# A change to a kernel

A Trainium2 kernel in raw Bass. Each change is traced through the code before it is run; then its result is given, and at the end why.

## The kernel

This version passes the check below. Parts that the changes do not touch are left out, as marked.

~~~python
from contextlib import ExitStack
from functools import partial
import numpy as np
import concourse.bass as bass
from concourse import mybir
ALU = mybir.AluOpType
ACT = mybir.ActivationFunctionType
AX_X = mybir.AxisListType.X
F32 = mybir.dt.float32
F32R = mybir.dt.float32r
I32 = mybir.dt.int32
P = 128
# ... lines 13 to 15 left out
QUARTERS = 4
RAW_SLOTS = 8
Q, K, V, O, G, F = range(6)
def adaln_attention_ffn(nc, x, ids_expert, ids_lora, w_cond, w_qkv, q_w, q_b, k_w, k_b, w_out,
                        w_base, b_base, lora_a, lora_b, w_ffn, b_ffn, ffn_a, ffn_b, gate_w, gate_b, out):
    B, S, D = x.shape
    E = w_cond.shape[0]
    KC = D // P
    NT = B * S // P
    PAIRS = NT // 2
    HEADS = 32
    DH = D // HEADS
    QO = D // QUARTERS
    OB = QO // P
    RANK = lora_a.shape[1]
    N_LORA = lora_a.shape[0]
    MAXR = ffn_a.shape[0]
    NG = gate_w.shape[0]
    AG = MAXR + NG
    R2 = 2 * RANK
    FCH = (D + AG) // 3
# ... lines 37 to 42 stand in the diff
    SCALE = float(DH) ** -0.5
    SLOPES = [float(np.float32(1.0) / np.float32(2.0) ** np.float32((h + 1) * 8.0 / HEADS)) for h in range(HEADS)]
    x_rows = x.rearrange("b s d -> (b s) d").rearrange("(t p) d -> t p d", p=P)
    out_rows = out.rearrange("b s d -> (b s) d").rearrange("(t p) d -> t p d", p=P)
    wc_rows = w_cond.rearrange("e (q ob p) i -> q ob e p i", q=QUARTERS, p=P)
    w_rows = {Q: w_qkv[0:D, :], K: w_qkv[D:2 * D, :], V: w_qkv[2 * D:3 * D, :], O: w_out, G: w_ffn}
    base_cols = w_base.rearrange("(k p) (i n) -> i p k n", p=P, n=P)
    lora_b_rows = lora_b.rearrange("n (o p) r -> n p o r", p=P)
    ffn_b_rows = ffn_b.rearrange("(o p) r -> p o r", p=P)
    def dram(name, chunked):
        return nc.dram_tensor(name, (NT, P, KC, P) if chunked else (NT, P, D), F32).ap()
    xT_d = dram("xT_d", True)
    cT_d = dram("cT_d", True)
    tr_d = {Q: dram("qT_d", True), K: dram("kT_d", True), V: dram("attT_d", True),
            O: dram("x1T_d", True)}
    g_d = nc.dram_tensor("g_d", (NT, R2, 2, FW), F32).ap()
    b_d = nc.dram_tensor("b_d", (FW,), F32).ap()
    act_src = {Q: cT_d, K: cT_d, V: cT_d, O: tr_d[V], F: tr_d[O]}
    with ExitStack() as ctx:
        def sb(name, shape, dt=F32, scope=ctx):
            return scope.enter_context(nc.sbuf_tensor(name, shape, dt))
# ... lines 64 to 67 left out
        ident = sb("ident", [P, P])
        ids_sb = sb("ids_sb", [1, 2 * B], I32)
# ... lines 70 to 75 left out
        seq_mask = sb("seq_mask", [R2, P])
# ... lines 77 to 83 left out
        x_st = sb("x_st", [P, 2, KC, 2, 2, S], F32R, cond)
        wc_raw = sb("wc_raw", [P, RAW_SLOTS, D], F32, cond)
        c_low = sb("c_low", [S, 2, 2, QO], F32, cond)
        cT_sb = sb("cT_sb", [P, 2, OB, P], F32, cond)
# ... lines 88 to 95 left out
        la_T = sb("la_T", [P, KC, R2])
        u_seq = sb("u_seq", [R2, P])
        u_st = sb("u_st", [P, P], F32R)
# ... lines 99 to 106 left out
        w_hi = {Q: w0_hi, K: w1_hi, V: w0_hi, O: w1_hi, G: wg_hi, F: w1_hi}
        w_lo = {Q: w0_lo, K: w1_lo, V: w0_lo, O: w1_lo, G: wg_lo, F: w1_lo}
        act_raw = sb("act_raw", [P, 2, KC, P])
# ... lines 110 to 113 left out
        aux = sb("aux", [P, 2, D], F32, until_o)
        tr_sb = sb("tr_sb", [P, 2, KC, P], F32, until_o)
        until_o.close()
        g_out = sb("g_out", [P, 2, FW], F32R)
        bias_row = sb("bias_row", [P, FW])
        over_tr = sb("over_tr", [P, 4 * D - 3 * FW])
# ... lines 120 to 122 left out
        rel = sb("rel", [P, S], F32, attn)
        smax = sb("smax", [P, HEADS], F32, attn)
# ... lines 125 to 135 stand in the diff
        q_in, k_in = (aux[:, n, :].rearrange("p (k n) -> p k n", k=KC) for n in range(2))
        v_nat = tr_sb[:, 0, :, :].rearrange("p k n -> p (k n)")
# ... lines 138 to 144 left out
        xps = [bank(f"xps{n}") for n in range(4)]
        acc3 = [acc[0], acc[1], wps[0]]
# ... lines 147 to 153 left out
        xT_loaded, xs_hi_ready, xs_lo_ready, c_low_ready, c_summed, c_ready, cpair_done, c_turned, cT_ready, cT_stored = (
# ... lines 155 to 158 left out
        act_loaded, act_hi_ready, act_lo_ready = (sem2(n) for n in ("act_loaded", "act_hi_ready", "act_lo_ready"))
        acc_done = [sem2(f"acc_done{c}_") for c in range(3)]
        acc_free = [sem(f"acc_free{c}") for c in range(3)]
        stats_step, var_ready, std_ready = (sem(n) for n in ("stats_step", "var_ready", "std_ready"))
        nat_ready, turned, tr_ready, tr_stored = (sem2(n) for n in ("nat_ready", "turned", "tr_ready", "tr_stored"))
# ... lines 164 to 169 left out
        mask_ready, bb_in, wb_loaded, bias_cleared, bias_add_in, bias_step, bias_col_ready, bias_stored, bias_row_in = (
# ... lines 171 to 173 left out
        ident_r_ready, comb_hi, g_stored = (sem(n) for n in ("ident_r_ready", "comb_hi", "g_stored"))
        la_turned, la_ready = (sem(n) for n in ("la_turned", "la_ready"))
        u_done, u_masked, u_step, u_ready = (sem(n) for n in ("u_done", "u_masked", "u_step", "u_ready"))
        fb_turned, fb_hi_ready, fb_lo_ready = (sem(n) for n in ("fb_turned", "fb_hi_ready", "fb_lo_ready"))
# ... lines 178 to 186 left out
        def over_tiles(eng, main, tail):
            def pair(j):
                main(2 * j + 1, j, 1)
                tail(2 * j, j, 0)
                main(2 * j + 2, j + 1, 0)
                tail(2 * j + 1, j, 1)
            main(0, 0, 0)
            with eng.Fori(0, PAIRS - 2) as j:
                pair(j)
            pair(PAIRS - 2)
            main(NT - 1, PAIRS - 1, 1)
            tail(NT - 2, PAIRS - 1, 0)
        def over_quarters(blocks, tiles, last_tail):
            for q in range(QUARTERS):
                blocks(q, 0)
                if q > 0:
                    last_tail(q - 1)
                blocks(q, 1)
                tiles(q)
            last_tail(QUARTERS - 1)
# ... lines 207 to 239 left out
        def over_last(eng, main, tail):
            def pair(j):
                main(2 * j + 1, j, 1)
                tail(2 * j, j, 0)
                main(2 * j + 2, j + 1, 0)
                tail(2 * j + 1, j, 1)
            main(0, 0, 0)
# ... lines 247 to 249 left out
            main(NT - 1, PAIRS - 1, 1)
            tail(NT - 2, PAIRS - 1, 0)
            tail(NT - 1, PAIRS - 1, 1)
        def uses(p, i):
# ... lines 254 to 263 stand in the diff
            return xps[2:4] if p == Q and b % 2 else wps
        def nothing(*_):
            pass
        def loads(p, b):
            if p < O:
                return KC * (p - 1) + b + 1
            return KC * (p - 1) + 4 * (b + 1) if p == O else KC * (p + 2) + b + 1
        block = ctx.enter_context(nc.Block())
        @block.sync
        def _(sp):
            start(sp, from_one_sp)
            sp.dma_start(ids_sb[0:1, 0:B], ids_expert.rearrange("(a n) -> a n", a=1)).then_inc(ids_in, 16)
            sp.dma_start(ids_sb[0:1, B:2 * B], ids_lora.rearrange("(a n) -> a n", a=1)).then_inc(ids_in, 16)
# ... lines 277 to 279 left out
            def load_block(q, m, s):
                if q == QUARTERS:
                    sp.dma_start(wc_raw[:, s, :], w_rows[Q][s * P:(s + 1) * P, :]).then_inc(wc_loaded[s], 16)
                else:
                    sp.dma_start(wc_raw[:, s, :], wc_rows[q, s % OB, (RAW_SLOTS * m + s) // OB, :, :]).then_inc(wc_loaded[s], 16)
# ... lines 285 to 288 left out
            def load_x(t, u):
                sp.dma_start(x_in[:, u, :, :].rearrange("p k n -> p (k n)"),
                             x_rows[bass.ds(t, 1), :, :].rearrange("a p d -> p (a d)")).then_inc(x_loaded[u], 16)
            def load_xT(q, t, i, u):
                sp.wait_ge(xs_lo_ready[u], PAIRS * q + i)
# ... lines 294 to 303 stand in the diff
                    if q == 0:
                        if not last:
# ... lines 306 to 309 left out
                        sp.dma_start(xT_d[bass.ds(t, 1), :, :, :].rearrange("a p k n -> p (a k n)"),
                                     x_tr[:, u, :, :].rearrange("p k n -> p (k n)")).then_inc(xT_stored[u], 16)
                    elif not last:
# ... lines 313 to 326 stand in the diff
                        sp.wait_ge(wc_turned[banks(s)[1]], turns(q, 0, s) + 1)
                        load_block(q, 1, s)
            def load_w(p, b):
                if not (p == K and isinstance(b, int) and b == 0):
                    sp.wait_ge(w_turned[1], blocks(p, b))
                if isinstance(b, int) and b == KC:
                    sp.dma_start(w_raw[0:MAXR, :], ffn_a).then_inc(w_loaded, 16)
                    sp.dma_start(w_raw[MAXR:AG, :], gate_w).then_inc(w_loaded, 16)
                elif p == O:
                    for g in range(4):
                        src = w_out.rearrange("n (c g d) -> n g c d", g=4, d=DH)[bass.ds(b * P, P), g, :, :]
                        sp.dma_start(w_raw[:, g * KC * DH:(g + 1) * KC * DH].rearrange("p (c d) -> p c d", d=DH), src).then_inc(w_loaded, 16)
                else:
                    sp.dma_start(w_raw[:, :], w_rows[p][bass.ds(b * P, P), :]).then_inc(w_loaded, 16)
            def load_act(p, t, i, u):
                sp.wait_ge(act_lo_ready[u], uses(p, i))
                if p == F and not (isinstance(t, int) and t < 2):
                    sp.wait_ge(u_done, t - 1)
# ... lines 345 to 361 stand in the diff
                sp.dma_start(act_raw[:, u, :, :].rearrange("p k n -> p (k n)"),
                             act_src[p][bass.ds(t, 1), :, :, :].rearrange("a p k n -> p (a k n)")).then_inc(act_loaded[u], 16)
            def load_lora(t, i, u):
                adapters = [sp.value_load(ids_sb[0:1, bass.ds(B + 2 * t + s, 1)], min_val=0, max_val=N_LORA - 1) for s in range(2)]
                if not (isinstance(t, int) and t == 0):
                    sp.wait_ge(la_turned, t)
# ... lines 368 to 377 stand in the diff
                if b:
                    sp.wait_ge(bias_step, 3 * b - 2)
                if b == KC:
                    sp.dma_start(w_raw[0:MAXR, :], ffn_a).then_inc(wb_loaded, 16)
# ... lines 382 to 392 stand in the diff
                sp.dma_start(bias_row[:, :], b_d.partition_broadcast(P)).then_inc(bias_row_in, 16)
                for w in range(2):
                    sp.dma_start(ffn_b_nat[:, :, w * MAXR:(w + 1) * MAXR], ffn_b_rows).then_inc(fb_loaded[w], 16)
            def load_qk(t, i, u):
                if not (isinstance(t, int) and t == 0):
                    sp.wait_ge(scores_done, 4 * t)
                sp.wait_ge(tr_stored[u], 16 * (uses(K, i) + 1) + 1)
                for n, (src, loaded) in enumerate(((tr_d[Q], q_loaded), (tr_d[K], k_loaded))):
                    sp.dma_start(aux[:, n, :], src[bass.ds(t, 1), :, :, :].rearrange("a p k n -> p (a k n)")).then_inc(loaded, 16)
            def main(p, t, i, u):
# ... lines 403 to 406 left out
                if p == V:
                    if isinstance(t, int) and t == 0:
                        for w in range(2):
                            sp.wait_ge(tr_stored[w], 16 * uses(K, 0) + 1)
                    load_qk(t, i, u)
                if p == O:
                    if isinstance(t, int) and t == 0:
                        sp.wait_ge(scores_done, 4 * NT)
                    sp.wait_ge(acc_free[1], NT * O + t)
                    sp.dma_start(aux[:, u, :], x_rows[bass.ds(t, 1), :, :].rearrange("a p d -> p (a d)")).then_inc(res_loaded[u], 16)
            def main_combine(t, i, u):
                if t + 2 < GT:
                    load_act(G, t + 2, i + 1, u)
                else:
                    load_act(F, u, 0, u)
                if t == 0:
                    for w in range(2):
                        sp.wait_ge(turned[w], uses(V, PAIRS) + 1)
                    sp.dma_start(bb_row[:, :], b_base.partition_broadcast(P)).then_inc(bb_in, 16)
                    sp.wait_ge(bias_cleared, 2)
                    with nc.allow_non_contiguous_dma(reason="biases by column"):
                        sp.dma_start(bias_add[:, 0:KC], b_ffn.rearrange("(k p) -> p k", p=P)).then_inc(bias_add_in, 16)
                        sp.dma_start(bias_add[MAXR:AG, KC:KC + 1], gate_b.rearrange("(p k) -> p k", k=1)).then_inc(bias_add_in, 16)
# ... lines 430 to 442 stand in the diff
                    load_act(F, t + 2, i + 1, u)
                if not (isinstance(t, int) and t == NT - 1):
                    load_lora(t + 1, i + u, 1 - u)
            def prep(p, b):
                if not (isinstance(b, int) and b >= KC - 1):
                    load_w(p + 1, b + 1)
                elif p == O:
                    if b == KC - 1:
                        load_w(G, KC)
                else:
                    load_w(p + 2, 0)
            def tail(p, t, i, u):
                sp.wait_ge(tr_ready[u], uses(p, i) + 2)
                sp.dma_start(tr_d[p][bass.ds(t, 1), :, :, :].rearrange("a p k n -> p (a k n)"),
                               tr_sb[:, 1 if p == V else u, :, :].rearrange("p k n -> p (k n)")).then_inc(tr_stored[u], 16)
            def tail_last(t, i, u):
                sp.wait_ge(acc_free[2], GT + t + 2)
                sp.dma_start(out_rows[bass.ds(t, 1), :, :].rearrange("a p d -> p (a d)"), nat[:, u, :]).then_inc(out_stored[u], 16)
            for s in range(RAW_SLOTS):
# ... lines 462 to 477 stand in the diff
                sp.wait_ge(tr_stored[u], 16 * PAIRS * 4 + 1)
                sp.wait_ge(xT_stored[u], 16 * PAIRS)
        @block.tensor
        def _(pe):
# ... lines 482 to 508 left out
            def tiles(q):
                def main(t, j, u):
# ... lines 511 to 531 left out
            for w in range(2):
                pe.wait_ge(cT_ready[w], QUARTERS * PAIRS + 1)
            def turn_w(p, b):
                rows = AG if isinstance(b, int) and b == KC else P
                extra = 16 if rows == AG else 0
                if p == Q:
                    pe.wait_ge(wc_loaded[b], 16 * (2 * QUARTERS + 1))
                else:
                    pe.wait_ge(w_loaded, 16 * loads(p, b) + extra)
                raw = wc_raw[:, b, :] if p == Q else w_raw[0:rows, :]
                for h in range(2):
                    if p != Q:
# ... lines 544 to 546 left out
                    for k in range(4):
                        last = nc.tensor.transpose(w_banks(p, b)[h][:, k * P:k * P + rows],
                                                   raw[:, (4 * h + k) * P:(4 * h + k + 1) * P], ident[0:rows, 0:rows])
                    last.then_inc(w_turned[h], 1)
            def lora_a_in(t):
# ... lines 552 to 573 stand in the diff
                for r in range(2):
# ... lines 575 to 584 stand in the diff
                    return
                half, chunks = step // 4, (2 * (step % 4), 2 * (step % 4) + 1)
                if step == 0:
                    pe.wait_ge(q_loaded, 16 * t + 16)
                    pe.wait_ge(k_loaded, 16 * t + 16)
                    if isinstance(t, int) and t == 0:
                        for w in range(2):
                            pe.wait_ge(tr_ready[w], uses(V, 0) + 1)
                    else:
                        pe.wait_ge(scores_biased, 4 * t + 1)
                if step == 4 and not (isinstance(t, int) and t == 0):
                    pe.wait_ge(tr_ready[1 - u], uses(V, i + u) + 1)
# ... lines 597 to 626 left out
            def main(p, t, i, u):
                pe.wait_ge(act_hi_ready[u], uses(p, i) + 1)
                pe.wait_ge(act_lo_ready[u], uses(p, i) + 1)
                for c in range(2):
                    pe.wait_ge(acc_free[c], NT * p + t + 1)
                    between = nothing
                    if p == V and not (isinstance(t, int) and t == 0):
                        between = partial((score, turn_early)[c], t - 1, i + u - 1, 1 - u)
                    if p == O and isinstance(t, int) and t == 0:
                        between = partial((score, turn_early)[c], NT - 1, PAIRS - 1, 1)
                    products(p, u, c, acc[c][:, :], slice(c * 512, (c + 1) * 512), True, between).then_inc(acc_done[c][u], 1)
            def main_combine(t, i, u):
                pe.wait_ge(act_hi_ready[u], uses(G, i) + 1)
# ... lines 640 to 655 stand in the diff
                for c in range(3):
                    pe.wait_ge(acc_free[c], (tiles_before(F) if c < 2 else GT) + t + 1)
                    products(F, u, c, acc3[c][:, 0:FCH], slice(c * FCH, (c + 1) * FCH), True)
                    if c == 0:
                        pe.wait_ge(u_ready, t + 1)
# ... lines 661 to 667 stand in the diff
                        if not (isinstance(t, int) and t == NT - 1):
                            turn_a(t + 1)
# ... lines 670 to 685 stand in the diff
                if p == V:
                    pe.wait_ge(v_spread, t + 1)
                    pe.wait_ge(tr_ready[1 - u], uses(V, i + u) + 1)
                    def weigh_v(g):
                        pe.wait_ge(pT_ready[g % 2], 2 * t + g // 2 + 2)
                        for n in range(4):
                            hp = 4 * g + n
                            for s in range(2):
                                col = hp // 2 % 4 * P + s * S
                                last = nc.tensor.matmul(xps[2 + hp // 8][S * (hp % 2):S * (hp % 2) + S, col:col + S],
# ... lines 696 to 708 left out
                pe.wait_ge(tr_ready[u], uses(p, i) + 1)
# ... lines 710 to 712 left out
            for b in range(KC):
                turn_w(Q, b)
            over_phases(pe, before, main, prep, tail, nothing)
            before(G)
            over_combine(pe, main_combine, tail)
            before_last()
            over_last(pe, main_last, nothing)
        @block.scalar
        def _(act):
            start(act, from_one_act)
            act.wait_ge(consts_ready, 1)
            def copy_c(q, t, j, u):
# ... lines 725 to 730 stand in the diff
                        act.wait_ge(cpair_done[w], PAIRS * q)
                for s in range(RAW_SLOTS):
                    for h, b in enumerate(banks(s)):
                        act.wait_ge(wc_turned[b], turns(q, m, s) + 1)
                        nc.scalar.activation(wc[:, 4 * m + s // OB, 4 * h:4 * h + 4, 0, s % OB * P:(s % OB + 1) * P],
                                             xps[b][:, :].rearrange("p (k n) -> p k n", k=4), ACT.Copy).then_inc(wc_hi_ready[b], 1)
            def tiles(q):
                def copy_x(t, i, u):
# ... lines 739 to 742 left out
                    nc.scalar.activation(x_tr[:, u, 0:4, :].rearrange("p k n -> p (k n)"), xps[2][:, :], ACT.Copy).then_inc(x_copied_a, 1)
                def split_hi(q, t, i, u):
# ... lines 745 to 750 left out
                    if not (q == 0 and isinstance(t, int) and t < 2):
                        act.wait_ge(cpair_done[u], PAIRS * q + i)
                    nc.scalar.activation(x_st[:, u, :, :, 0, :], x_tr[:, u, :, :].rearrange("p k (s n) -> p k s n", s=2),
                                         ACT.Copy).then_inc(xs_hi_ready[u], 1)
                def main(t, j, u):
                    if not (isinstance(t, int) and t == NT - 1):
                        split_hi(q, t + 1, j + u, 1 - u)
                    elif q < QUARTERS - 1:
                        split_hi(q + 1, 0, 0, 0)
                    for s in range(2):
                        if s:
                            act.wait_ge(cpair_done[u], PAIRS * q + j + 1)
                        else:
                            act.wait_ge(cfirst_done, NT * q + t + 1)
                        if not (q == 0 and isinstance(t, int) and t == 0):
                            act.wait_ge(c_summed[s], NT * q + t)
# ... lines 767 to 773 stand in the diff
                if p == Q and b == 0:
                    for w in range(2):
                        act.wait_ge(cpair_done[w], PAIRS * QUARTERS)
                if isinstance(b, int) and b == 0 and p >= 1:
                    for w in range(2):
                        act.wait_ge(acc_done[1][w], uses(p - 1, 0))
                for h in range(2):
                    act.wait_ge(w_turned[h], blocks(p, b) + 1)
                    cols = slice(0, AG) if last_block else bass.ds(off + b * P, P)
# ... lines 783 to 789 stand in the diff
            def copy_a(t):
# ... lines 791 to 797 stand in the diff
                    act.wait_ge(pT_used[g % 2], (2 * t if g % 2 == 0 else t) + 2)
                elif g == 0:
# ... lines 800 to 802 left out
                nc.scalar.activation(pT_sb[:, g % 2, :, :].rearrange("p a n -> p (a n)"), xps[g % 2][:, :], ACT.Copy).then_inc(pT_ready[g % 2], 1)
            def exponentials(t):
                for g in range(4):
                    act.wait_ge(shifted, 4 * t + g + 1)
                    part = scores[:, 8 * g:8 * g + 8, :]
                    nc.scalar.activation(part, part, ACT.Exp).then_inc(exp_ready, 1)
            def main(p, t, i, u):
# ... lines 810 to 821 left out
                if p in (Q, K):
                    act.wait_ge(var_ready, NT * p + t + 1)
                    nc.scalar.activation(std_rstd[:, 0:1], mean_var[:, 1:2], ACT.Sqrt, bias=eps_col[:, 0:1]).then_inc(std_ready, 1)
            def main_combine(t, i, u):
                if t + 1 < GT:
                    split_act(G, t + 1, i + u, 1 - u)
                else:
                    split_act(F, 0, 0, 0)
# ... lines 830 to 847 stand in the diff
                    copy_a(t + 1)
                act.wait_ge(gate_step, 6 * t + 2)
                nc.scalar.activation(gate[:, 2, :], gate[:, 1, :], ACT.Exp).then_inc(gate_exp, 1)
                act.wait_ge(aT_done, t + 1)
                act.wait_ge(acc_free[2], GT + t + 1)
                nc.scalar.activation(aT_st[:, :], wps[1][:, 0:P], ACT.Copy).then_inc(aT_ready, 1)
            def prep(p, b):
                split_w(p + 1, b)
            def tail(p, t, i, u):
# ... lines 857 to 860 left out
                if p == V:
                    act.wait_ge(tr_stored[1 - u], 16 * uses(p, i + u) + 1)
                else:
                    act.wait_ge(tr_stored[u], 16 * uses(p, i) + 1)
# ... lines 865 to 872 left out
                last.then_inc(tr_ready[u], 1)
            def mid(p, t, i, u):
# ... lines 875 to 883 left out
                for s in range(2):
                    pairs = v_bd[:, s, :, :].rearrange("p (g m) d -> p g m d", g=4)
                    for two in range(2):
                        last = nc.scalar.activation(pairs[two * S:(two + 1) * S, :, :, two * DH:(two + 1) * DH],
# ... lines 888 to 894 stand in the diff
            for b in range(KC):
                split_w(Q, b)
            over_phases(act, nothing, main, prep, tail, mid)
            over_combine(act, main_combine, tail)
            before_last()
            over_last(act, main_last, nothing)
        @block.vector
        def _(dve):
            start(dve, from_one_dve)
            dve.wait_ge(cols_in, 64)
            nc.vector.tensor_scalar(ln_cols[:, 0:2, :], ln_cols[:, 0:2, :], SCALE, None, ALU.mult).then_inc(cols_scaled, 1)
            def copy_blocks(q, m):
                for s in range(RAW_SLOTS):
                    for h, b in enumerate(banks(s)):
                        dve.wait_ge(wc_hi_ready[b], turns(q, m, s) + 1)
                        hi, lo = (wc[:, 4 * m + s // OB, 4 * h:4 * h + 4, a, s % OB * P:(s % OB + 1) * P] for a in range(2))
                        nc.vector.tensor_tensor(lo, xps[b][:, :].rearrange("p (k n) -> p k n", k=4),
                                                hi.bitcast(F32), ALU.subtract).then_inc(wc_lo_ready[b], 1)
            def tiles(q):
# ... lines 914 to 927 left out
                def main(t, j, u):
# ... lines 929 to 957 left out
            def bias_max(t, g):
                n, part = 4 * t + g, scores[:, 8 * g:8 * g + 8, :]
# ... lines 960 to 963 left out
            def normalize(t, g):
                n, part = 4 * t + g, scores[:, 8 * g:8 * g + 8, :]
# ... lines 966 to 986 left out
            def main(p, t, i, u):
# ... lines 988 to 1013 left out
                if p == O:
                    dve.wait_ge(turned[u], uses(p, i) + 1)
                    if isinstance(t, int) and t == 0:
                        dve.wait_ge(turned[1], uses(O, 0) + 1)
                    dve.wait_ge(res_loaded[u], 16 * i + 16)
                    for c in range(2):
                        dve.wait_ge(acc_done[c][u], uses(p, i) + 1)
                        part = (slice(None), u, slice(c * 512, (c + 1) * 512))
                        nc.vector.tensor_tensor(nat[part], acc[c][:, :], aux[part], ALU.add).then_inc(acc_free[c], 1)
            def base_bias(b):
                n = AG if b == KC else P
                dve.wait_ge(wb_loaded, 16 * (b + 1) + (16 if b == KC else 0))
                nc.vector.tensor_tensor(nat[0:n, 0, :], w_raw[0:n, :], bb_row[0:n, :], ALU.mult).then_inc(bias_step, 1)
# ... lines 1027 to 1030 left out
            def main_combine(t, i, u):
                if t == 0:
                    for w in range(2):
                        dve.wait_ge(turned[w], uses(V, PAIRS) + 1)
                    nc.vector.tensor_copy(ident_r[:, :], ident[:, :]).then_inc(ident_r_ready, 1)
                    nc.vector.memset(bias_col[:, :], 0.0).then_inc(bias_cleared, 1)
                    nc.vector.memset(bias_add[:, :], 0.0).then_inc(bias_cleared, 1)
# ... lines 1038 to 1045 stand in the diff
                    dve.wait_ge(bias_cleared, 2)
                    for w in range(2):
                        dve.wait_ge(turned[w], uses(O, PAIRS) + 1)
                if t <= KC:
                    base_bias(t)
                if t == KC:
                    dve.wait_ge(bias_add_in, 32)
                    dve.wait_ge(bias_step, 3 * KC + 3)
                    nc.vector.tensor_tensor(bias_col[:, 0:KC], bias_col[:, 0:KC], bias_add[:, 0:KC], ALU.add).then_inc(bias_col_ready, 1)
                    nc.vector.tensor_tensor(bias_col[0:AG, KC:KC + 1], bias_col[0:AG, KC:KC + 1], bias_add[0:AG, KC:KC + 1], ALU.add).then_inc(bias_col_ready, 1)
            def before_last():
                for r in range(2):
                    dve.wait_ge(fb_hi_ready, 2)
                    nc.vector.tensor_tensor(fb_lo[:, 0, r * 512:(r + 1) * 512], xps[2 + r][:, :],
                                            fb_hi[:, 0, r * 512:(r + 1) * 512].bitcast(F32), ALU.subtract).then_inc(fb_lo_ready, 1)
                dve.wait_ge(bias_row_in, 16)
# ... lines 1062 to 1068 stand in the diff
                nc.vector.tensor_copy(u_st[0:R2, :], u_seq[:, :]).then_inc(u_step, 1)
                nc.vector.tensor_copy(u_st[R2:2 * R2, :], u_seq[:, :]).then_inc(u_step, 1)
                dve.wait_ge(u_step, 3 * t + 2)
                nc.vector.tensor_tensor(u_st[2 * R2:3 * R2, :], u_seq[:, :], u_st[0:R2, :].bitcast(F32), ALU.subtract).then_inc(u_step, 1)
# ... lines 1073 to 1086 stand in the diff
                nc.vector.tensor_tensor(ag[:, :], acc[0][:, 0:AG], bias_row[:, 0:AG], ALU.add).then_inc(ag_ready, 1)
                dve.wait_ge(ag_ready, t + 1)
                nc.vector.tensor_reduce(gate[:, 0, 0:1], ag[:, MAXR:AG], AX_X, ALU.max).then_inc(gate_step, 1)
                dve.wait_ge(gate_step, n + 1)
                nc.vector.tensor_scalar(gate[:, 1, :], ag[:, MAXR:AG], gate[:, 0, 0:1], None, ALU.subtract).then_inc(gate_step, 1)
# ... lines 1092 to 1094 left out
                nc.vector.tensor_tensor(gate[:, 4, 0:1], gate[:, 3, 0:1], gate[:, 3, 1:2], ALU.mult).then_inc(gate_step, 1)
                dve.wait_ge(gate_step, n + 4)
                nc.vector.tensor_tensor(gate[:, 5, 0:1], gate[:, 4, 0:1], gate[:, 3, 2:3], ALU.mult).then_inc(gate_step, 1)
# ... lines 1098 to 1101 left out
                nc.vector.tensor_scalar(a_msk[:, 32:64], ag[:, 32:64], gate[:, 5, 0:1], None, ALU.mult).then_inc(gate_step, 1)
# ... lines 1103 to 1117 left out
        def _(pool):
# ... lines 1119 to 1130 left out
            for q in range(QUARTERS):
                def main(t, j, u):
# ... lines 1133 to 1158 left out
            def shift(t):
                for g in range(4):
                    part = scores[:, 8 * g:8 * g + 8, :]
                    pool.wait_ge(max_ready, 4 * t + g + 1)
                    nc.gpsimd.tensor_tensor(part, part, smax[:, 8 * g:8 * g + 8].unsqueeze(2).to_broadcast([P, 8, S]), ALU.subtract).then_inc(shifted, 1)
            def main(p, t, i, u):
# ... lines 1165 to 1211 left out
~~~

## The check

Each version is built for the chip and then run in the instruction-level simulator with its race detector on. The run must end, and the outputs must be finite and agree with the reference within bounds. A version can fail by a data race, a semaphore race, a deadlock, NaN or inf, wrong values, a read of memory that it has not written, or a refusal by the build. The simulator fills memory that was never written with NaN and refuses most reads of bytes that still belong to an earlier tile. The race detector takes semaphore waits and drains, with what follows from them, as order. Queue order serves between TensorE's matmuls and transposes, except in the row-tile case below; on another engine it does not order a compute instruction's write after an earlier compute instruction's read, whatever the distance. It also counts as data races, when nothing orders them, two engines on one PSUM bank and 32-partition quadrant, reads included; two matmuls from different row tiles of one tiling mode into one bank and quadrant; and two Pool instructions in which different Q7 cores both read or both write the same 16 partitions, the cores being counted from each operand's start partition. A wait on an engine's compute instruction covers its earlier compute instructions. Most reads of SBUF or PSUM bytes last written under another tensor's name are refused, padding included.

## Change 1, to the kernel above

~~~diff
--- before.py
+++ after.py
@@ -37,6 +37,8 @@
     FW = D + AG
     LT = B * RANK // P
     GT = KC + LT
+    ADAPTER_TILES = {2 + 2 * a: a for a in range(LT)}
+    COLUMN_TILES = {t: n for n, t in enumerate(t for t in range(GT) if t not in ADAPTER_TILES)}
     assert S * 2 == P and FCH * 3 == D + AG and 4 * R2 == P and 2 * MAXR == P and NG == 4
     assert RAW_SLOTS == KC and E * OB == 2 * RAW_SLOTS and OB == 2 and E == 8
     assert D % 512 == 0 and NT % 2 == 0 and HEADS * S == 2048
@@ -125,11 +127,11 @@
         ssum = sb("ssum", [P, HEADS], F32, attn)
         attn.close()
         combine = ExitStack()
-        bb_row = sb("bb_row", [P, D], F32, combine)
         ident_r = sb("ident_r", [P, P], F32R, combine)
         bias_col = sb("bias_col", [P, KC + 1], F32, combine)
         bias_add = sb("bias_add", [P, KC + 1], F32, combine)
         bias_part = sb("bias_part", [P, KC], F32, combine)
+        bb_row = sb("bb_row", [P, D], F32, combine)
         combine.close()
         gl_st = sb("gl_st", [P, 2, FW], F32R)
         la_raw = sb("la_raw", [R2, D])
@@ -254,10 +256,10 @@
             return PAIRS * min(p, G) + (GT // 2 if p == F else 0) + i
         def tiles_before(p):
             return NT * min(p, G) + (GT if p == F else 0)
-        def acts_in(p, i):
-            if p == G and i >= KC // 2:
-                return 16 * (uses(G, KC // 2) + P // RANK * (i - KC // 2 + 1))
-            return 16 * (uses(p, i) + 1 + (LT // 2 * (P // RANK - 1) if p == F else 0))
+        def acts_in(p, i, u):
+            last = GT if p == F else 2 * i + u if p == G else -1
+            adapters = sum(t % 2 == u and t <= last for t in ADAPTER_TILES)
+            return 16 * (uses(p, i) + 1 + (P // RANK - 1) * adapters)
         def blocks(p, b):
             return KC * p + b
         def w_banks(p, b):
@@ -294,10 +296,6 @@
                 sp.wait_ge(xT_stored[u], 16 * PAIRS)
                 sp.dma_start(x_tr[:, u, :, :].rearrange("p k n -> p (k n)"),
                              xT_d[bass.ds(t, 1), :, :, :].rearrange("a p k n -> p (a k n)")).then_inc(xT_loaded[u], 16)
-            def store_c(q, t, j, u):
-                sp.wait_ge(cT_ready[u], PAIRS * q + j + 2)
-                sp.dma_start(cT_d[bass.ds(t, 1), :, OB * q:OB * q + OB, :].rearrange("a p k n -> p (a k n)"),
-                             cT_sb[:, u, :, :].rearrange("p k n -> p (k n)")).then_inc(cT_stored[u], 16)
             def tiles(q):
                 def main(t, j, u):
                     last = isinstance(t, int) and t >= NT - 2
@@ -313,14 +311,15 @@
                         load_xT(q, t + 2, j + 1, u)
                     if last and q < QUARTERS - 1:
                         load_xT(q + 1, u, 0, u)
-                    if last and q == QUARTERS - 1:
-                        load_act(Q, u, 0, u)
                     if isinstance(t, int):
                         load_next(q, {0: (2, 3), NT - 3: (4, 5), NT - 2: (6,), NT - 1: (7,)}[t])
+                    if q == QUARTERS - 1 and isinstance(t, int) and t == NT - 1:
+                        for w in range(2):
+                            load_act(Q, w, 0, w)
                 load_next(q, (0, 1))
                 if q == QUARTERS - 1:
                     load_w(K, 0)
-                over_tiles(sp, main, partial(store_c, q))
+                over_tiles(sp, main, nothing)
             def reload(q, m):
                 if m == 0:
                     for s in range(RAW_SLOTS):
@@ -345,17 +344,18 @@
                 if p == Q and isinstance(t, int) and t < 2:
                     for w in range(2):
                         sp.wait_ge(xs_lo_ready[w], PAIRS * QUARTERS)
+                        sp.wait_ge(cpair_done[w], PAIRS * QUARTERS)
                     sp.wait_ge(cT_stored[u], 16 * (PAIRS * (QUARTERS - 1) + 1) + 1)
                 if p == O:
                     sp.wait_ge(tr_stored[u], 16 * (uses(V, i) + 1) + 1)
                 if p == F:
                     sp.wait_ge(tr_stored[u], 16 * (uses(O, i) + 1) + 1)
                 if p == G:
-                    if t < KC:
-                        sp.dma_start(act_raw[:, u, :, :], base_cols[t, :, :, :]).then_inc(act_loaded[u], 16)
+                    if t in COLUMN_TILES:
+                        sp.dma_start(act_raw[:, u, :, :], base_cols[COLUMN_TILES[t], :, :, :]).then_inc(act_loaded[u], 16)
                         return
                     for n in range(P // RANK):
-                        adapter = sp.value_load(ids_sb[0:1, bass.ds(B + P // RANK * (t - KC) + n, 1)], min_val=0, max_val=N_LORA - 1)
+                        adapter = sp.value_load(ids_sb[0:1, bass.ds(B + P // RANK * ADAPTER_TILES[t] + n, 1)], min_val=0, max_val=N_LORA - 1)
                         sp.dma_start(act_raw[:, u, :, n * RANK:(n + 1) * RANK],
                                      lora_b_rows[bass.ds(adapter, 1), :, :, :].rearrange("a p o r -> p (a o) r")).then_inc(act_loaded[u], 16)
                     return
@@ -368,10 +368,14 @@
                 for s, n in enumerate(adapters):
                     sp.dma_start(la_raw[s * RANK:(s + 1) * RANK, :],
                                  lora_a[bass.ds(n, 1), :, :].rearrange("a r i -> (a r) i")).then_inc(la_loaded[s], 16)
-                if not (isinstance(t, int) and t < 2):
+                if isinstance(t, int) and t < 2:
+                    sp.wait_ge(g_stored, 16 * LT)
+                    if t == 1:
+                        sp.wait_ge(acc_done[2][1], GT // 2)
+                else:
                     sp.wait_ge(acc_done[2][u], GT // 2 + i)
                 for n in range(4):
-                    sp.dma_start(gl_st[n * R2:(n + 1) * R2, u, :].bitcast(F32),
+                    sp.dma_start(gl_st[n * R2:(n + 1) * R2, 1 - u, :].bitcast(F32),
                                  g_d[bass.ds(t, 1), :, n % 2, :].rearrange("a r n -> (a r) n")).then_inc(gl_loaded[u], 16)
             def load_base_block(b):
                 sp.wait_ge(w_turned[1], blocks(G, KC) + 1)
@@ -382,11 +386,12 @@
                     sp.dma_start(w_raw[MAXR:AG, :], gate_w).then_inc(wb_loaded, 16)
                 else:
                     sp.dma_start(w_raw[:, :], w_ffn[b * P:(b + 1) * P, :]).then_inc(wb_loaded, 16)
-            def spread_bias():
+            def store_bias():
                 sp.wait_ge(bias_col_ready, 2)
                 with nc.allow_non_contiguous_dma(reason="a bias column to a row"):
                     sp.dma_start(b_d[AG:FW].rearrange("(k p) -> p k", p=P), bias_col[:, 0:KC]).then_inc(bias_stored, 16)
                     sp.dma_start(b_d[0:AG].rearrange("(p k) -> p k", k=1), bias_col[0:AG, KC:KC + 1]).then_inc(bias_stored, 16)
+            def spread_bias():
                 sp.wait_ge(bias_stored, 32)
                 for w in range(2):
                     sp.wait_ge(tr_stored[w], 16 * uses(O, PAIRS) + 1)
@@ -430,13 +435,17 @@
                 if t <= KC:
                     load_base_block(t)
                 if t == KC + 1:
+                    store_bias()
+                if t - 1 in ADAPTER_TILES:
+                    store_lora(t - 1)
+                if t == GT - 2:
                     spread_bias()
-                if t > KC:
-                    store_lora(t - 1)
+                    load_lora(0, 0, 0)
             def store_lora(t):
                 for c in range(3):
                     sp.wait_ge(acc_free[c], (NT * G if c < 2 else 0) + t + 2)
-                sp.dma_start(g_d[4 * (t - KC):4 * (t - KC) + 4, :, :, :].rearrange("t r a n -> (t r) a n"),
+                n = ADAPTER_TILES[t]
+                sp.dma_start(g_d[4 * n:4 * n + 4, :, :, :].rearrange("t r a n -> (t r) a n"),
                              g_out[:, :, :].bitcast(F32)).then_inc(g_stored, 16)
             def main_last(t, i, u):
                 if not (isinstance(t, int) and t >= NT - 2):
@@ -462,16 +471,12 @@
                 load_block(0, 0, s)
             for u in range(2):
                 load_x(u, u)
-            over_quarters(reload, tiles, lambda q: store_c(q, NT - 1, PAIRS - 1, 1))
+            over_quarters(reload, tiles, nothing)
             for u in range(2):
                 sp.wait_ge(cT_stored[u], 16 * QUARTERS * PAIRS + 1)
                 sp.wait_ge(w_turned[u], KC)
             over_phases(sp, nothing, main, prep, tail, nothing)
             over_combine(sp, main_combine, tail)
-            store_lora(GT - 1)
-            sp.wait_ge(g_stored, 16 * LT)
-            sp.wait_ge(bias_col_ready, 2)
-            load_lora(0, 0, 0)
             over_last(sp, main_last, tail_last)
             for u in range(2):
                 sp.wait_ge(out_stored[u], 16 * PAIRS + 1)
@@ -552,22 +557,25 @@
                 for s in range(2):
                     pe.wait_ge(la_loaded[s], 16 * t + 16)
                 if not (isinstance(t, int) and t == 0):
-                    pe.wait_ge(u_masked, t)
                     pe.wait_ge(la_ready, t)
+                else:
+                    pe.wait_ge(tr_ready[0], uses(O, PAIRS) + 1)
             def turn_a(t):
                 for k in range(KC):
-                    last = nc.tensor.transpose(xps[2][:, k * R2:(k + 1) * R2], la_raw[:, k * P:(k + 1) * P], ident[0:R2, 0:R2])
+                    last = nc.tensor.transpose(xps[0][:, k * R2:(k + 1) * R2], la_raw[:, k * P:(k + 1) * P], ident[0:R2, 0:R2])
                 last.then_inc(la_turned, 1)
             def lora_u(t, u):
                 pe.wait_ge(la_ready, t + 1)
+                if not (isinstance(t, int) and t == 0):
+                    pe.wait_ge(u_masked, t)
                 for k in range(KC):
-                    last = nc.tensor.matmul(xps[2][0:R2, 256:256 + P], la_T[:, k, :], act_raw[:, u, k, :],
+                    last = nc.tensor.matmul(xps[1][0:R2, 0:P], la_T[:, k, :], act_raw[:, u, k, :],
                                             start=(k == 0), stop=(k == KC - 1))
                 last.then_inc(u_done, 1)
             def before(p):
                 for h in range(2):
                     pe.wait_ge(w_lo_ready[h], blocks(p + 1, 1 if p == G else 0))
-            def before_last():
+            def turn_ffn_b():
                 for w in range(2):
                     pe.wait_ge(fb_loaded[w], 16)
                     pe.wait_ge(tr_ready[w], uses(O, PAIRS) + 1)
@@ -575,10 +583,8 @@
                     for o in range(4):
                         last = nc.tensor.transpose(xps[2 + r][:, o * P:(o + 1) * P], ffn_b_nat[:, 4 * r + o, :], ident[:, :])
                 last.then_inc(fb_turned, 1)
-                pe.wait_ge(fb_lo_ready, 2)
-                lora_a_in(0)
-                turn_a(0)
-                pe.wait_ge(act_loaded[0], acts_in(F, 0))
+            def before_last():
+                pe.wait_ge(act_loaded[0], acts_in(F, 0, 0))
                 lora_u(0, 0)
             def score(t, i, u, step):
                 if step >= 8:
@@ -640,16 +646,22 @@
                 pe.wait_ge(act_lo_ready[u], uses(G, i) + 1)
                 if t == 0:
                     pe.wait_ge(ident_r_ready, 1)
+                n = COLUMN_TILES.get(t, 0)
                 for c in range(3):
                     pe.wait_ge(acc_free[c], (NT * G if c < 2 else 0) + t + 1)
-                    first, end = (max(c * FCH, min((c + 1) * FCH, AG + n * P)) for n in (t, t + 1))
-                    plain = t >= KC or first == end
+                    first, end = (max(c * FCH, min((c + 1) * FCH, AG + m * P)) for m in (n, n + 1))
+                    plain = t not in COLUMN_TILES or first == end
                     last = products(G, u, c, acc3[c][:, 0:FCH], slice(c * FCH, (c + 1) * FCH), True)
                     if not plain:
                         last = nc.tensor.matmul(acc3[c][:, first - c * FCH:end - c * FCH], ident_r[:, :],
-                                                ident_r[:, first - AG - t * P:end - AG - t * P],
+                                                ident_r[:, first - AG - n * P:end - AG - n * P],
                                                 start=False, stop=True, skip_group_check=True)
                     last.then_inc(acc_done[c][u], 1)
+                    if t == GT - 1 and c == 0:
+                        lora_a_in(0)
+                        turn_a(0)
+                    if t == GT - 1 and c == 1:
+                        turn_ffn_b()
             def main_last(t, i, u):
                 pe.wait_ge(act_hi_ready[u], uses(F, i) + 1)
                 pe.wait_ge(act_lo_ready[u], uses(F, i) + 1)
@@ -661,7 +673,7 @@
                         pe.wait_ge(gl_loaded[u], 64 * (i + 1))
                         if not (isinstance(t, int) and t == NT - 1):
                             lora_a_in(t + 1)
-                    last = nc.tensor.matmul(acc3[c][:, 0:FCH], u_st[:, :], gl_st[:, u, c * FCH:(c + 1) * FCH],
+                    last = nc.tensor.matmul(acc3[c][:, 0:FCH], u_st[:, :], gl_st[:, 1 - u, c * FCH:(c + 1) * FCH],
                                             start=False, stop=True, skip_group_check=True)
                     if c == 0:
                         last.then_inc(ag_done, 1)
@@ -670,16 +682,18 @@
                     if c == 1:
                         pe.wait_ge(a_ready, 2 * t + 2)
                         nc.tensor.transpose(wps[1][:, 0:P], a_parts[:, :, :].rearrange("p a r -> p (a r)"), ident[:, :]).then_inc(aT_done, 1)
-                if not (isinstance(t, int) and t == NT - 1):
-                    pe.wait_ge(act_loaded[1 - u], acts_in(F, i + u))
-                    lora_u(t + 1, 1 - u)
                 pe.wait_ge(aT_ready, t + 1)
+                if isinstance(t, int) and t == 0:
+                    pe.wait_ge(fb_lo_ready, 2)
                 for c in range(3):
                     first = AG if c == 0 else 0
                     for n, w in enumerate((fb_hi, fb_lo)):
                         last = nc.tensor.matmul(acc3[c][:, first:FCH], aT_st[:, :], w[:, 0, c * FCH + first - AG:(c + 1) * FCH - AG],
                                                 start=False, stop=(n == 1), skip_group_check=True)
                     last.then_inc(acc_done[c][u], 1)
+                if not (isinstance(t, int) and t == NT - 1):
+                    pe.wait_ge(act_loaded[1 - u], acts_in(F, i + u, 1 - u))
+                    lora_u(t + 1, 1 - u)
             def prep(p, b):
                 turn_w(p + 1, b)
             def tail(p, t, i, u):
@@ -725,6 +739,13 @@
                 act.wait_ge(c_turned[u], PAIRS * q + j + 2)
                 act.wait_ge(cT_stored[u], 16 * (PAIRS * q + j) + 1)
                 nc.scalar.activation(cT_sb[:, u, :, :].rearrange("p o n -> p (o n)"), wps[u][:, 0:QO], ACT.Copy).then_inc(cT_ready[u], 1)
+            def store_c(q, t, j, u):
+                act.wait_ge(cT_ready[u], PAIRS * q + j + 2)
+                act.dma_start(cT_d[bass.ds(t, 1), :, OB * q:OB * q + OB, :].rearrange("a p k n -> p (a k n)"),
+                              cT_sb[:, u, :, :].rearrange("p k n -> p (k n)")).then_inc(cT_stored[u], 16)
+            def close_c(q, t, j, u):
+                copy_c(q, t, j, u)
+                store_c(q, t, j, u)
             def copy_blocks(q, m):
                 if q > 0 and m == 0:
                     for w in range(2):
@@ -767,7 +788,7 @@
                         nc.scalar.activation(c_low[:, s, :, :].rearrange("p a n -> p (a n)"), acc[s][S:P, :], ACT.Copy).then_inc(c_low_ready[s], 1)
                 if q == 0:
                     split_hi(0, 0, 0, 0)
-                over_tiles(act, main, partial(copy_c, q))
+                over_tiles(act, main, partial(close_c, q))
             def split_w(p, b):
                 last_block = isinstance(b, int) and b == KC
                 n, off = (AG, 0) if last_block else (P, AG if p == G else 0)
@@ -783,7 +804,7 @@
                     nc.scalar.activation(w_hi[p][:, 4 * h:4 * h + 4, cols],
                                          w_banks(p, b)[h][:, :].rearrange("p (k n) -> p k n", k=4)[:, :, 0:n], ACT.Copy).then_inc(w_hi_ready[h], 1)
             def split_act(p, t, i, u):
-                act.wait_ge(act_loaded[u], acts_in(p, i))
+                act.wait_ge(act_loaded[u], acts_in(p, i, u))
                 c = 2 if p == F or p == G and not (isinstance(i, int) and i == 0) else 1
                 act.wait_ge(acc_done[c][u], uses(p, i) - (uses(G, 0) if c == 2 else 0))
                 nc.scalar.activation(act_hi[:, u, :, :], act_raw[:, u, :, :], ACT.Copy).then_inc(act_hi_ready[u], 1)
@@ -791,7 +812,7 @@
                 act.wait_ge(la_turned, t + 1)
                 if not (isinstance(t, int) and t == 0):
                     act.wait_ge(u_done, t)
-                nc.scalar.activation(la_T[:, :, :].rearrange("p k r -> p (k r)"), xps[2][:, 0:KC * R2], ACT.Copy).then_inc(la_ready, 1)
+                nc.scalar.activation(la_T[:, :, :].rearrange("p k r -> p (k r)"), xps[0][:, 0:KC * R2], ACT.Copy).then_inc(la_ready, 1)
             def copy_probs(t, i, u, g):
                 act.wait_ge(pT_done, 4 * t + g + 1)
                 if g >= 2:
@@ -830,18 +851,20 @@
                 for c in range(3):
                     act.wait_ge(acc_done[c][u], (uses(G, 0) if c < 2 else 0) + i + 1)
                     part = slice(c * FCH, (c + 1) * FCH)
-                    if t >= KC and c == 0:
-                        for w in range(2):
-                            act.wait_ge(tr_stored[w], 16 * uses(O, PAIRS) + 1)
-                        if t > KC:
-                            act.wait_ge(g_stored, 16 * (t - KC))
-                    dst = w_hi[F][:, t, part] if t < KC else g_out[:, 0, part]
+                    if t in ADAPTER_TILES and c == 0:
+                        if ADAPTER_TILES[t] == 0:
+                            for w in range(2):
+                                act.wait_ge(tr_stored[w], 16 * uses(O, PAIRS) + 1)
+                        else:
+                            act.wait_ge(g_stored, 16 * ADAPTER_TILES[t])
+                    dst = w_hi[F][:, COLUMN_TILES[t], part] if t in COLUMN_TILES else g_out[:, 0, part]
                     nc.scalar.activation(dst, acc3[c][:, 0:FCH], ACT.Copy).then_inc(comb_hi, 1)
+                    if t == GT - 1 and c == 0:
+                        copy_a(0)
             def before_last():
                 act.wait_ge(fb_turned, 1)
                 for r in range(2):
                     nc.scalar.activation(fb_hi[:, 0, r * 512:(r + 1) * 512], xps[2 + r][:, :], ACT.Copy).then_inc(fb_hi_ready, 1)
-                copy_a(0)
             def main_last(t, i, u):
                 if not (isinstance(t, int) and t == NT - 1):
                     split_act(F, t + 1, i + u, 1 - u)
@@ -888,7 +911,7 @@
                                                     heads[s * S:(s + 1) * S, :, :, two, :], ACT.Copy)
                 last.then_inc(v_spread, 1)
             act.wait_ge(cols_scaled, 1)
-            over_quarters(copy_blocks, tiles, lambda q: copy_c(q, NT - 1, PAIRS - 1, 1))
+            over_quarters(copy_blocks, tiles, lambda q: close_c(q, NT - 1, PAIRS - 1, 1))
             for w in range(2):
                 act.wait_ge(cpair_done[w], QUARTERS * PAIRS)
             split_act(Q, 0, 0, 0)
@@ -1038,8 +1061,8 @@
                 for c in range(3):
                     dve.wait_ge(comb_hi, 3 * t + c + 1)
                     part = slice(c * FCH, (c + 1) * FCH)
-                    hi = w_hi[F][:, t, part] if t < KC else g_out[:, 0, part]
-                    lo = w_lo[F][:, t, part] if t < KC else g_out[:, 1, part]
+                    hi = w_hi[F][:, COLUMN_TILES[t], part] if t in COLUMN_TILES else g_out[:, 0, part]
+                    lo = w_lo[F][:, COLUMN_TILES[t], part] if t in COLUMN_TILES else g_out[:, 1, part]
                     nc.vector.tensor_tensor(lo, acc3[c][:, 0:FCH], hi.bitcast(F32), ALU.subtract).then_inc(acc_free[c], 1)
                 if t == 0:
                     dve.wait_ge(bb_in, 16)
@@ -1062,7 +1085,7 @@
                 split_u(0, 0, 0)
             def split_u(t, i, u):
                 dve.wait_ge(u_done, t + 1)
-                nc.vector.tensor_tensor(u_seq[:, :], xps[2][0:R2, 256:256 + P], seq_mask[:, :], ALU.mult).then_inc(u_masked, 1)
+                nc.vector.tensor_tensor(u_seq[:, :], xps[1][0:R2, 0:P], seq_mask[:, :], ALU.mult).then_inc(u_masked, 1)
                 dve.wait_ge(u_masked, t + 1)
                 if not (isinstance(t, int) and t == 0):
                     dve.wait_ge(acc_done[2][1 - u], GT // 2 + i + u)
@@ -1073,14 +1096,14 @@
                 nc.vector.tensor_tensor(u_st[3 * R2:4 * R2, :], u_seq[:, :], u_st[0:R2, :].bitcast(F32), ALU.subtract).then_inc(u_ready, 1)
             def main_last(t, i, u):
                 gates(t)
-                if not (isinstance(t, int) and t == NT - 1):
-                    split_u(t + 1, i + u, 1 - u)
                 dve.wait_ge(out_stored[u], 16 * i + 1)
                 for c in range(3):
                     dve.wait_ge(acc_done[c][u], (uses(F, 0) if c < 2 else GT // 2) + i + 1)
                     first = AG if c == 0 else 0
                     nc.vector.tensor_tensor(nat[:, u, c * FCH + first - AG:(c + 1) * FCH - AG], acc3[c][:, first:FCH],
                                             bias_row[:, c * FCH + first:(c + 1) * FCH], ALU.add).then_inc(acc_free[c], 1)
+                if not (isinstance(t, int) and t == NT - 1):
+                    split_u(t + 1, i + u, 1 - u)
             def gates(t):
                 n = 6 * t
                 dve.wait_ge(ag_done, t + 1)
~~~

### Trace

1. Hunks in order.
   - Maps `ADAPTER_TILES` and `COLUMN_TILES` interleave the two kinds of combine tile.
   - `bb_row` moves behind `bias_part`.
   - `acts_in` takes `u`.
   - `store_c` moves from SP to ACT, and the SP lambdas go.
   - `load_act(Q)` moves to tile NT-1 and gains `cpair_done` waits.
   - G loads follow the maps, and the gl_st slot becomes `1 - u`.
   - `store_bias` and `spread_bias` are split. `store_lora` and `load_lora(0)` move into the combine.
   - `turn_a` goes to xps[0] and `lora_u` to xps[1]. `turn_ffn_b` and `turn_a(0)` run inside tile GT-1.
   - PE runs `lora_u(t+1)` last in `main_last`. ACT and DVE follow, with `copy_a(0)` earlier and `split_u` later.

2. Numbers. `4 * R2 == P` gives RANK 16, and `2 * MAXR == P` gives AG 68, FW 1092, FCH 364. NT = B/2 and LT = B/8. B is not printed. With B = 32, LT = 4, GT = 12, NT = 16, PAIRS = 8. The adapters are tiles 2, 4, 6, 8, and the columns are 0, 1, 3, 5, 7, 9, 10, 11 mapped to 0..7. Every column block is written once.

3. Does `acts_in` count right? Each adapter tile raises act_loaded[0] by 8*16 rather than 16.
   - Tile 2 (i=1, u=0): 16*(uses+1+7). Tile 10: 16*(uses+1+28). Tile 11 (u=1): no extra.
   - F with u=0 adds 28 and u=1 adds 0, and p < G has last = -1.
   
   All agree with the increments.

4. `store_c` on ACT. Copy j waits `cT_stored[u], 16 * (PAIRS * q + j) + 1`, then the store waits `cT_ready[u], PAIRS * q + j + 2`, which that copy raises. At most one store per parity is in flight, so no partial sum meets a wait. ACT may issue DMAs. The last tile of each quarter goes through `close_c` in the last tail, so the SP wait for 16*4*PAIRS+1 is met.

5. What went from SP with those cT_ready waits? `load_act(Q)` writes act_raw while the condition-phase tensors may still be in use. It now waits `cpair_done[w], PAIRS * QUARTERS` and both xs_lo_ready. Does that hang? The call sits after `load_next` of tile NT-1. PE's last tile then needs only ACT, DVE and Pool work and loads already issued. cT_stored comes from ACT's own queue. No cycle shows.

6. g_out from tile 2. ACT waits tr_stored for all of O before adapter 0, which frees aux and tr_sb. SP stores at t=3 after `acc_free[c]` reaches t+2 for tile 2. ACT tile 4 waits g_stored 16. SP at t=3 first needs act_lo_ready of tile 3 (split by Pool in main 2) and bias_step from DVE main 2, and neither depends on ACT tile 4. The last store is at SP t=9, so `16 * LT` is met at t=10.

7. Bias order. `store_bias` runs at t=9 and `spread_bias` at GT-2 = 10. For LT = 4 the order holds. With LT = 2 it would reverse and hang on bias_stored, but the size is not printed. That leaves a small doubt.

8. Combine overlay in bytes. ident_r 0-512, bias_col, bias_add and bias_part to about 616, and bb_row about 616-4712. gl_st slot 0 is 0-4368, slot 1 is 4368-8736, and la_raw follows.
   - Tile 0 of the last phase loads slot 1 at combine t=10, while PE still reads ident_r for tiles 10 and 11. Those bytes are disjoint.
   - Slot 1 meets the end of bb_row, last read by `base_bias(8)`. `bias_col_ready` follows it on DVE, and SP has passed `bias_stored`.
   - Slot 0 is written for tile 1 after `acc_done[2][1], GT // 2`, raised by tile 11's c=2 matmul, which covers all ident_r reads.
   - Both writers into the old attention bytes, SP's bb_row and DVE's others, still wait turned for all of V, so swapping places loses nothing.

9. gl_st later. Tile t uses slot 1-u in both the load and the matmul. Tile 2 reuses tile 0's slot after `acc_done[2][0]` reaches GT/2+1. gl_loaded[u] rises 64 per tile, matching `64 * (i + 1)`.

10. PSUM at tile 11. Of the two tr_ready counters, `lora_a_in(0)` waits only tr_ready[0]. Could the copy of the last O tile, parity 1, still read xps[0]? The tr_ready copies are ACT's, and PE has waited act_hi_ready of tile 11, an ACT instruction after that tail. A wait on it covers earlier ones. `turn_ffn_b` waits both tr_ready and fb_loaded, whose load is issued at SP t=10 without need of tile 11. The Trainium skill on PSUM counts a collision by bank and quadrant. xps[0], xps[1], xps[2:4] and the acc banks are distinct.

11. fb_turned now comes before PE's c=2 product of tile 11. Could fb_hi overwrite weights that product reads? ACT's `before_last` follows its own main 11, which waits `acc_done[2][1]`, so the product is over. DVE's fb_lo waits fb_hi_ready, and PE's first use waits `fb_lo_ready, 2`.

12. Last phase by hand, t=0.
    - PE: acc 0, u_ready 1, gl_loaded 64, la_ready 1, ag_done, then turn_a(1) into xps[0], which copy_a(0) has finished reading.
    - ACT copy_a(1) waits la_turned 2 and u_done 1, both given.
    - PE finishes the fb matmuls, then lora_u(1) waits la_ready 2 and u_masked 1, so xps[1] is free.
    - DVE does the gates and evacuation, then split_u(1) waits u_done 2 and acc_done[2][0] of tile 0.
    - PE tile 1 waits u_ready 2.
    
    A middle tile repeats this, and tile NT-1 skips all next-tile work on every engine. SP `load_act(F, t+2)` needs u_done t+1, from lora_u(t), issued at the end of t-1. No cycle.

13. Identity columns: `first - AG - n * P` with n the column number stays in 0..128, and adapter tiles are plain. hi and lo use the same map, so F weights land in order.

14. The riskiest access is gl_st slot 1 loaded at GT-2 over bb_row's end beside live ident_r. It is closed by the bias_stored wait and the swapped layout. Unprinted overlays and B leave some doubt, but no printed line fails, so the forecast is that the version passes.

Verdict before the run: it passes the check (chance of passing: 77 in 100).

### Result

The version passed the check. It also gave the right result on a Trainium2 chip.

## Why change 1 passed

A near version failed with a data race:

~~~text
RaceCondition: Single-core race (core 0)
WRITE(act_raw) without proper synchronization with prior op READ(x_st) which is PE instruction #1755, but this WRITE is only synchronized with PE instructions through #1754. The current op is SDMA packets on HWDGE queue of SP (qSPDynamicHW) engines 0,1,2,3,4,5,6,7,8,9,10,11,12,13,14,15 (#159 on engine 0).
Prior Instruction I-5701 :  PE Matmult out=[dt.float32@acc0_set:[[512, 128], [1, 512]]] in=[dt.float32r@wc_set:R[PE_tmp_5699][[32768, 128], [1, 512]], dt.float32r@x_st_set:[[4096, 128], [1, 128]]] start_tensor_calc=True stop_tensor_calc=False tile_size=(128, 128) tile_position=(0, 0) 
[cut]
~~~

From that version to this one (the hunks that bear on the fault; 3 others are left out):

~~~diff
--- before.py
+++ after.py
@@ -312,8 +312,9 @@
                     if last and q < QUARTERS - 1:
                         load_xT(q + 1, u, 0, u)
-                    if last and q == QUARTERS - 1:
-                        load_act(Q, u, 0, u)
                     if isinstance(t, int):
                         load_next(q, {0: (2, 3), NT - 3: (4, 5), NT - 2: (6,), NT - 1: (7,)}[t])
+                    if q == QUARTERS - 1 and isinstance(t, int) and t == NT - 1:
+                        for w in range(2):
+                            load_act(Q, w, 0, w)
                 load_next(q, (0, 1))
                 if q == QUARTERS - 1:
@@ -344,4 +345,5 @@
                     for w in range(2):
                         sp.wait_ge(xs_lo_ready[w], PAIRS * QUARTERS)
+                        sp.wait_ge(cpair_done[w], PAIRS * QUARTERS)
                     sp.wait_ge(cT_stored[u], 16 * (PAIRS * (QUARTERS - 1) + 1) + 1)
                 if p == O:
~~~

The break could most easily come where SP loads `act_raw` for phase Q over bytes that held `x_st`. `load_act` waits on `xs_lo_ready[w]`, which says the low half of `x_st` was written. It does not say PE has read it. The matmuls of a tile come after that split.

In the near version `load_act(Q, u, 0, u)` ran at tiles NT-2 and NT-1 with only those waits and `cT_stored`. The message names `WRITE(act_raw)` from SP's HWDGE queue against a PE Matmult's `READ(x_st)`, #1755, with order only through #1754.

This version adds `sp.wait_ge(cpair_done[w], PAIRS * QUARTERS)` for both parities and issues both loads at tile NT-1. ACT waits `cpair_done[u], PAIRS * q + j + 1` for the tile of pair j and parity u in quarter q, so `PAIRS * QUARTERS` is the last pair's count. Both counts together cover every `x_st` read. The loads also come after that tile's `load_next`, so these waits hold back no block load; whether the earlier place would have stalled is not run.

The rule is the check's: a DMA's write over bytes that a compute instruction read needs a wait or a drain, with what follows from them, that covers the earlier read. It comes from the check and the message. Before the change the same load stood with the old waits; SP's `cT_ready` waits in `store_c`, now moved to ACT, likely supplied the order.

The trace in hindsight. The forecast was right. Step 5 decided it: it asked what went with SP's `cT_ready` waits and closed `act_raw` with `cpair_done[w], PAIRS * QUARTERS`. It did not name `x_st`, which the near run does. Step 5's "PE's last tile then needs only ACT, DVE and Pool work and loads already issued" rested partly on left-out PE lines, and step 10 on left-out tail lines; the pass settles both for the simulator. B = 32 in step 2 was assumed. The doubt in step 7 about LT = 2 concerns another size and stays not run. Step 14 ranked the `gl_st` load riskiest, while the near run failed earlier, at `act_raw`.

To carry over. When stores and their waits move from one queue to another, check each DMA left on the old queue that overwrites reused bytes. Where the last reader is a compute instruction, it needs a wait that covers that reader, here `cpair_done`, and not only the writer, here `xs_lo_ready`.
